# A change to a kernel

A Trainium2 kernel in Tile. Each change is traced through the code before it is run; then its result is given, and at the end why.

## The inputs

The reference program's inputs, by name, type and shape:

~~~text
L0_attn_x: float32 [2, 512, 512]
L0_attn_Wq: float32 [4096, 512]
L0_attn_Wk: float32 [1024, 512]
L0_attn_Wv: float32 [1024, 512]
L0_attn_Wo: float32 [512, 4096]
L0_attn_q_norm_w: float32 [128]
L0_attn_k_norm_w: float32 [128]
L0_ffn_gate_w: int32 [1376, 512]
L0_ffn_gate_s: float32 [1376]
L0_ffn_up_w: int32 [1376, 512]
L0_ffn_up_s: float32 [1376]
L0_ffn_down_w: int32 [512, 1376]
L0_ffn_down_s: float32 [512]
~~~

## The kernel

This version passes the check below. Lines that stand in the diff are not repeated here, as marked.

~~~python
import math
from contextlib import ExitStack
import concourse.bass as bass
import concourse.tile as tile
from concourse import mybir
from concourse.bass import ts
from concourse.masks import make_identity
from concourse._compat import with_exitstack
F32 = mybir.dt.float32
I32 = mybir.dt.int32
AF = mybir.ActivationFunctionType
ALU = mybir.AluOpType
AX = mybir.AxisListType
ENG = mybir.EngineType
P = 128
B, S, DM = 2, 512, 512
H, HKV, HD = 32, 8, 128
G = H // HKV
DFF = 1376
T = B * S
NT = T // P
# ... lines 22 to 52 stand in the diff
    ctx: ExitStack,
    tc: tile.TileContext,
    x: bass.AP,
    xt: bass.AP,
    wqt: bass.AP,
    wkt: bass.AP,
    wvt: bass.AP,
    wot: bass.AP,
    qnw: bass.AP,
    knw: bass.AP,
    gwt: bass.AP,
    gs: bass.AP,
    uwt: bass.AP,
    us: bass.AP,
    dwt: bass.AP,
    ds: bass.AP,
    out: bass.AP,
):
    nc = tc.nc
    PSUM = bass.MemoryType.PSUM
    ctx.enter_context(
        tc.manual_schedule(engines={ENG.PE, ENG.DVE, ENG.Activation, ENG.Pool, ENG.SP})
# ... lines 75 to 96 stand in the diff
    def layernorm(dst, src, name):
        stats = small.tile([P, 6], F32, tag="stats", name=f"stats_{name}")
        nc.vector.bn_stats(stats, src)
        mv = small.tile([P, 2], F32, tag="mv", name=f"mv_{name}")
        nc.vector.bn_aggr(mv, stats)
        ve = small.tile([P, 1], F32, tag="ve", name=f"ve_{name}")
        nc.vector.tensor_scalar_add(ve, mv[:, 1:2], LN_EPS)
# ... lines 104 to 125 stand in the diff
                rhs=x1T[b][:, kc, :],
                start=(kc == 0),
                stop=(kc == NK - 1),
            )
            if kc < NK - 1:
                return
            if name == "g":
                pg = got["pg"]
                gcol = gs_sb[:fw, fc : fc + 1]
                sg = act.tile([P, S], F32, tag="sg", name=f"sg_{fc}_{b}")
                got["sg"] = sg
                nc.scalar.activation(sg[:fw, :], pg[:fw, :], AF.Sigmoid, scale=gcol)
                nc.vector.scalar_tensor_tensor(
                    sg[:fw, :], pg[:fw, :], gcol, sg[:fw, :], ALU.mult, ALU.mult
# ... lines 140 to 147 stand in the diff
                    ALU.mult,
                    ALU.mult,
# ... lines 150 to 172 stand in the diff
    queue = []
# ... lines 174 to 219 stand in the diff
            w_o[g] = wo
            nc.sync.dma_start(wo, wot[ts(g, G * HD), :].rearrange("(h p) c -> p h c", p=P))
# ... lines 222 to 237 stand in the diff
        nc.sync.dma_start(ds_sb, ds.to_broadcast([P, DM]))
        make_identity(nc, ident)
        nc.gpsimd.memset(nhalf, -0.5)
        for h in range(G):
            nc.gpsimd.iota(
                rel[ts(h, Q), :],
                pattern=[[1, S]],
                base=-(S - Q),
                channel_multiplier=-1,
                allow_small_or_imprecise_dtypes=True,
            )
            nc.gpsimd.affine_select(
                out=rel[ts(h, Q), :],
                in_=rel[ts(h, Q), :],
                compare_op=ALU.is_ge,
                fill=NEG_INF,
                base=S - Q,
                pattern=[[-1, S]],
                channel_multiplier=1,
            )
        pr_of = []
        for i in range(NTB):
# ... lines 260 to 266 stand in the diff
                nc.gpsimd.tensor_scalar(
# ... lines 268 to 350 stand in the diff
            got = {}
            def tile_of(a):
                w = i * P + (a + 1) * Q
                if a == 0:
                    got["nmax"] = small.tile([P, NQ], F32, tag="nmax", name=f"nmax_{key}")
                    got["den"] = small.tile([P, NQ], F32, tag="den", name=f"den_{key}")
                sc = ps_s.tile([P, S], F32, tag="sc", name=f"sc_{key}_{a}")
                nc.tensor.matmul(
                    sc[:, :w],
                    lhsT=qTs[u][:, a, :, :],
                    rhs=tiles[g, b][0][:, :w],
                    start=True,
                    stop=True,
                )
                row = pr_of[i][:, a, :w]
                nc.vector.tensor_tensor_reduce(
                    out=row,
                    in0=sc[:, :w],
                    in1=bias[g][:, S - w :],
                    scale=-1.0,
                    scalar=MAX_INIT,
                    op0=ALU.add,
                    op1=ALU.min,
                    accum_out=got["nmax"][:, a : a + 1],
                )
                nc.scalar.activation(
                    row,
                    row,
                    AF.Exp,
                    bias=got["nmax"][:, a : a + 1],
                    scale=-1.0,
                    accum_out=got["den"][:, a : a + 1],
                )
                if a == NQ - 1:
                    qTs.pop(u)
            def divide():
                rden = small.tile([P, NQ], F32, tag="rden", name=f"rden_{key}")
                nc.vector.reciprocal(rden, got["den"])
                for c in range(NQ):
# ... lines 390 to 401 stand in the diff
                for a in range(NQ):
                    nc.tensor.transpose(pt[:, ts(a, P)], pr_of[i][:, a, ts(j, P)], ident)
                if j % 2 == 0:
# ... lines 405 to 416 stand in the diff
                    rhs=prTs.pop((u, j)),
                    start=(j == 0),
# ... lines 419 to 525 stand in the diff
            down += 1
            fw = min(P, DFF - fc * P)
# ... lines 528 to 542 stand in the diff
            )
        z = ffn.tile([P, DM], F32, tag="z", name=f"z_{t}", bufs=2)
        nc.vector.tensor_tensor(z, po, ds_sb, ALU.mult)
        nc.gpsimd.tensor_add(z, z, y[:, t, :])
        o = ffn.tile([P, DM], F32, tag="o", name=f"o_{t}", bufs=2)
        layernorm(o, z, f"b{t}")
        nc.sync.dma_start(out[ts(t, P), :], o)
def kernel(**inputs):
    import numpy as np
    import concourse.bacc as bacc
    from concourse.bass_utils import run_bass_kernel_spmd
    a = {k: np.asarray(v) for k, v in inputs.items()}
    x = a["L0_attn_x"].reshape(T, DM)
    def columns(v):
        padded = np.zeros(NF * P, v.dtype)
        padded[:DFF] = v
        return padded.reshape(NF, P).T
    laid_out = {
        "x": x,
        "xt": x.T,
        "wqt": a["L0_attn_Wq"].T,
        "wkt": a["L0_attn_Wk"].T,
        "wvt": a["L0_attn_Wv"].T,
        "wot": a["L0_attn_Wo"].T,
        "qnw": a["L0_attn_q_norm_w"].reshape(HD, 1),
        "knw": a["L0_attn_k_norm_w"].reshape(HD, 1),
        "gwt": a["L0_ffn_gate_w"].T,
        "gs": columns(a["L0_ffn_gate_s"]),
        "uwt": a["L0_ffn_up_w"].T,
        "us": columns(a["L0_ffn_up_s"]),
        "dwt": a["L0_ffn_down_w"].T,
        "ds": a["L0_ffn_down_s"].reshape(1, DM),
    }
    nc = bacc.Bacc("TRN2", target_bir_lowering=False, num_devices=1)
    arrays, args = {}, []
    for name, v in laid_out.items():
        v = np.ascontiguousarray(v)
        arrays[f"in_{name}_dram"] = v
        args.append(
            nc.dram_tensor(
                f"in_{name}_dram", v.shape, mybir.dt.from_np(v.dtype), kind="ExternalInput"
            ).ap()
        )
    args.append(nc.dram_tensor("out_dram", (T, DM), F32, kind="ExternalOutput").ap())
    with tile.TileContext(nc) as tc:
        post_ln_block(tc, *args)
    r = run_bass_kernel_spmd(nc, [arrays], core_ids=[0])
    return r.results[0]["out_dram"].reshape(B, S, DM)
~~~

## The check

Each version is built for the chip and then run in the instruction-level simulator with its race detector on. The run must end, and the outputs must be finite and agree with the reference within bounds. A version can fail by a data race, a semaphore race, a deadlock, NaN or inf, wrong values, a read of memory that it has not written, or a refusal by the build. The simulator fills memory that was never written with NaN and refuses most reads of bytes that still belong to an earlier tile. Tile gives a tile its slot at its first write; tiles of one tag take their slots in the order in which the code first writes them, while other ready work may be reordered; a deadlock over slots is found when the kernel is built.

## Change 1, to the kernel above

~~~diff
--- before.py
+++ after.py
@@ -22,31 +22,47 @@
 NTB = S // P
 NK = DM // P
 NF = -(-DFF // P)
+NH = NF // 2 + 1
 Q = 32
 NQ = P // Q
+W3 = 3 * HD
+WO = DM // 2
 RMS_EPS = 1e-6
 LN_EPS = 1e-5
 NEG_INF = -1e30
 MAX_INIT = 3e38
-LEAD = 3
+LEAD = 2
 _START = 2 ** (-(2 ** (-(math.log2(H) - 3))))
 SLOPES = [_START * _START**i for i in range(H)]
 MM = 512 * 4 / 2.4e3
 TR = 0.107
-def merge(main, fill):
-    total_m = sum(c for c, _ in main) or 1.0
-    total_f = sum(c for c, _ in fill) or 1.0
-    i = j = 0
-    dm = df = 0.0
-    while i < len(main) or j < len(fill):
-        if j >= len(fill) or (i < len(main) and dm / total_m < df / total_f):
-            c, f = main[i]
-            i += 1
-            dm += c
+def cols(n):
+    return n / 512 * MM
+def merge(*streams):
+    streams = [s for s in streams if s]
+    total = [sum(p[0] for p in s) or 1e-3 for s in streams]
+    done = [0.0] * len(streams)
+    at = [0] * len(streams)
+    last = [0.0] * len(streams)
+    now = 0.0
+    while True:
+        open_ = [k for k, s in enumerate(streams) if at[k] < len(s)]
+        if not open_:
+            return
+        ready = {k: last[k] + streams[k][at[k]][1] for k in open_}
+        due = [k for k in open_ if ready[k] <= now + 1e-6]
+        if due:
+            k = min(due, key=lambda k: (streams[k][at[k]][0] > 0, done[k] / total[k]))
         else:
-            c, f = fill[j]
-            j += 1
-            df += c
+            k = min(open_, key=lambda k: ready[k])
+        cost, _, f = streams[k][at[k]]
+        f()
+        at[k] += 1
+        done[k] += cost
+        now += cost
+        last[k] = now
+def run(pieces):
+    for _, _, f in pieces:
         f()
 @with_exitstack
 def post_ln_block(
@@ -75,22 +91,21 @@
     )
     const = ctx.enter_context(tc.tile_pool(name="const", bufs=1))
     small = ctx.enter_context(tc.tile_pool(name="small", bufs=4))
-    wst = ctx.enter_context(tc.tile_pool(name="wst", bufs=2))
+    xts = ctx.enter_context(tc.tile_pool(name="xts", bufs=B))
+    big = ctx.enter_context(tc.tile_pool(name="big", bufs=3))
     act = ctx.enter_context(tc.tile_pool(name="act", bufs=2))
-    ps_mm = ctx.enter_context(tc.tile_pool(name="ps_mm", bufs=2, space=PSUM))
+    ps_f = ctx.enter_context(tc.tile_pool(name="ps_f", bufs=3, space=PSUM))
     ps_s = ctx.enter_context(tc.tile_pool(name="ps_s", bufs=2, space=PSUM))
     ps_t = ctx.enter_context(tc.tile_pool(name="ps_t", bufs=2, space=PSUM))
-    ps_o = ctx.enter_context(tc.tile_pool(name="ps_o", bufs=2, space=PSUM))
+    ps_o = ctx.enter_context(tc.tile_pool(name="ps_o", bufs=1, space=PSUM))
     y = const.tile([P, NT, DM], F32, tag="y", name="y")
-    xts = ctx.enter_context(tc.tile_pool(name="xts", bufs=B))
     xT = [xts.tile([P, NK, S], F32, tag="xT", name=f"xT_{b}") for b in range(B)]
     x1T = {}
-    hT = {0: const.tile([P, NF, S], F32, tag="hT", name="hT_0")}
     gs_sb = const.tile([P, NF], F32, tag="gs", name="gs_sb")
     us_sb = const.tile([P, NF], F32, tag="us", name="us_sb")
     ds_sb = const.tile([P, DM], F32, tag="ds", name="ds_sb")
     ident = const.tile([P, P], F32, tag="ident", name="ident")
-    nhalf = const.tile([P, G + 1], F32, tag="nhalf", name="nhalf")
+    nhalf = const.tile([P, 2 * (G + 1)], F32, tag="nhalf", name="nhalf")
     rel = const.tile([P, S], F32, tag="rel", name="rel")
     def rsqrt(dst, src, n):
         nc.gpsimd.tensor_tensor(dst, src, nhalf[:, :n], ALU.pow)
@@ -104,22 +119,74 @@
         rstd = small.tile([P, 1], F32, tag="rstd", name=f"rstd_{name}")
         rsqrt(rstd, ve, 1)
         nc.vector.tensor_scalar(dst, src, mv[:, 0:1], rstd, ALU.subtract, ALU.mult)
-    def ffn_up(fc, b):
+    def sums_a(s, a, eng):
+        eng[0].tensor_tensor(s[0], a[1][0], a[1][1], ALU.add)
+        eng[1].tensor_tensor(s[2], a[0][0], a[1][0], ALU.subtract)
+        eng[0].tensor_tensor(s[1], s[0], a[0][0], ALU.subtract)
+        eng[0].tensor_tensor(s[3], a[0][1], s[1], ALU.subtract)
+    def sums_b(t, b, eng):
+        eng[0].tensor_tensor(t[0], b[0][1], b[0][0], ALU.subtract)
+        eng[1].tensor_tensor(t[1], b[1][1], t[0], ALU.subtract)
+        eng[0].tensor_tensor(t[2], b[1][1], b[0][1], ALU.subtract)
+        eng[1].tensor_tensor(t[3], b[1][0], t[1], ALU.subtract)
+    def seven(a, s, b, t, width, name, done, gap):
+        bank = {}
+        plan = [
+            (1, "a", lambda c: a(0, 0, c), lambda c: b(0, 0, c), 0.0),
+            (2, "c", lambda c: a(0, 1, c), lambda c: b(1, 0, c), 0.0),
+            (5, "b", lambda c: s(0, c), lambda c: t(0, c), 0.0),
+            (6, "a", lambda c: s(1, c), lambda c: t(1, c), 0.0),
+            (7, "a", lambda c: s(2, c), lambda c: t(2, c), gap),
+            (4, "a", lambda c: a(1, 1, c), lambda c: t(3, c), gap),
+            (3, "b", lambda c: s(3, c), lambda c: b(1, 1, c), 0.0),
+        ]
+        fresh = {1, 2, 5}
+        def mm(which, k, c, lhs, rhs):
+            if which in fresh and c == 0:
+                bank[k] = ps_f.tile([P, width], F32, tag="f", name=f"p{k}_{name}")
+            nc.tensor.matmul(
+                bank[k],
+                lhsT=lhs(c),
+                rhs=rhs(c),
+                start=(which in fresh and c == 0),
+                stop=(c == 1),
+                skip_group_check=True,
+            )
+            if c == 1:
+                done(which, bank[k])
+        pieces = []
+        for which, k, lhs, rhs, g in plan:
+            for c in range(2):
+                pieces.append(
+                    (
+                        cols(width),
+                        g if c == 0 else 0.0,
+                        lambda which=which, k=k, c=c, lhs=lhs, rhs=rhs: mm(which, k, c, lhs, rhs),
+                    )
+                )
+        return pieces
+    hT = {}
+    stage = {}
+    def ffn_up(n, fc, b):
         f0, fw = fc * P, min(P, DFF - fc * P)
         got = {}
         pieces = []
         def load():
-            for name, src in (("g", gwt), ("u", uwt)):
-                wi = wst.tile([P, NK, P], I32, tag=f"w{name}i", name=f"w{name}i_{fc}_{b}")
+            if not stage:
+                st = big.tile([P, 6, NK, P], F32, tag="w", name="stage")
+                stage["i"] = st.bitcast(I32)
+                stage["f"] = st
+            for k, (name, src) in enumerate((("g", gwt), ("u", uwt))):
+                wi = stage["i"][:, k]
                 nc.sync.dma_start(
                     wi[:, :, :fw], src[:, f0 : f0 + fw].rearrange("(kc p) f -> p kc f", p=P)
                 )
-                wf = wst.tile([P, NK, P], F32, tag=f"w{name}f", name=f"w{name}f_{fc}_{b}")
+                wf = stage["f"][:, 2 + 2 * k + n % 2]
                 nc.gpsimd.tensor_copy(wf[:, :, :fw], wi[:, :, :fw])
                 got[name] = wf
         def mm(name, kc):
             if kc == 0:
-                got["p" + name] = ps_mm.tile([P, S], F32, tag="mm", name=f"p{name}_{fc}_{b}")
+                got["p" + name] = ps_f.tile([P, S], F32, tag="f", name=f"p{name}_{fc}_{b}")
             nc.tensor.matmul(
                 got["p" + name][:fw, :],
                 lhsT=got[name][:, kc, :fw],
@@ -140,8 +207,11 @@
                 )
             else:
                 ucol = us_sb[:fw, fc : fc + 1]
+                half, k = divmod(fc, NH)
+                if (b, half) not in hT:
+                    hT[b, half] = hidden(b, half)
                 nc.vector.scalar_tensor_tensor(
-                    hT[b][:fw, fc, :],
+                    hT[b, half][:fw, k, :],
                     got["pu"][:fw, :],
                     ucol,
                     got["sg"][:fw, :],
@@ -150,23 +220,16 @@
                 )
         for name in ("g", "u"):
             for kc in range(NK):
-                pieces.append((MM, lambda name=name, kc=kc: mm(name, kc)))
+                pieces.append((MM, 0.0, lambda name=name, kc=kc: mm(name, kc)))
         return load, pieces
-    def norm1(t):
-        layernorm(y[:, t, :], y[:, t, :], f"a{t}")
-    def x1_transpose(t):
-        pt = ps_t.tile([P, NK, P], F32, tag="pt", name=f"ptx_{t}")
-        for kc in range(NK):
-            nc.tensor.transpose(pt[:, kc, :], y[:, t, ts(kc, P)], ident)
-        b, i = divmod(t, NTB)
-        if i == 0:
-            x1T[b] = xts.tile([P, NK, S], F32, tag="xT", name=f"x1T_{b}")
-        nc.vector.tensor_copy(x1T[b][:, :, ts(i, P)], pt)
+    def hidden(b, half):
+        pool, tag = (big, "w") if b == 0 else (ffn, f"h{half}")
+        return pool.tile([P, NH, S], F32, tag=tag, name=f"hT_{b}_{half}")
     ups = [(fc, b) for b in range(B) for fc in range(NF)]
     loaded = {}
     def load_up(n):
         if n < len(ups):
-            load, pieces = ffn_up(*ups[n])
+            load, pieces = ffn_up(n, *ups[n])
             load()
             loaded[n] = pieces
     next_up = 0
@@ -174,46 +237,63 @@
     def up_pieces(budget):
         nonlocal next_up, queue
         got, spent = [], 0.0
-        while spent < budget:
+        while spent < budget and (queue or next_up < len(ups)):
             if not queue:
-                queue = loaded.pop(next_up)
                 n = next_up
                 next_up += 1
-                c0, f0 = queue[-1]
-                def last(f0=f0, n=n):
-                    f0()
+                queue = list(range(2 * NK))
+                owner["n"] = n
+            n, k = owner["n"], queue.pop(0)
+            def piece(n=n, k=k):
+                loaded[n][k][2]()
+                if k == 2 * NK - 1:
+                    loaded.pop(n)
                     load_up(n + 2)
-                queue[-1] = (c0, last)
-            got.append(queue.pop(0))
-            spent += got[-1][0]
+            got.append((MM, 0.0, piece))
+            spent += MM
         return got
+    owner = {}
+    def x1_transpose(t):
+        b, i = divmod(t, NTB)
+        pt = ps_t.tile([P, NK, P], F32, tag="pt", name=f"ptx_{t}")
+        for kc in range(NK):
+            nc.tensor.transpose(pt[:, kc, :], y[:, t, ts(kc, P)], ident)
+        if i == 0:
+            x1T[b] = xts.tile([P, NK, S], F32, tag="xT", name=f"x1T_{b}")
+        nc.vector.tensor_copy(x1T[b][:, :, ts(i, P)], pt)
+    def norm_pieces(t):
+        return [
+            (0.0, 1.5, lambda: layernorm(y[:, t, :], y[:, t, :], f"a{t}")),
+            (4 * TR, 4.0, lambda: x1_transpose(t)),
+        ]
     with ExitStack() as att:
         xp = att.enter_context(tc.tile_pool(name="xp", bufs=1))
         wpool = att.enter_context(tc.tile_pool(name="wpool", bufs=2))
-        kvp = att.enter_context(tc.tile_pool(name="kvp", bufs=4))
-        qp = att.enter_context(tc.tile_pool(name="qp", bufs=LEAD + 2))
+        kvp = att.enter_context(tc.tile_pool(name="kvp", bufs=3))
+        qp = att.enter_context(tc.tile_pool(name="qp", bufs=2 * LEAD + 2))
         soft = att.enter_context(tc.tile_pool(name="soft", bufs=2))
-        tmp = att.enter_context(tc.tile_pool(name="tmp", bufs=2))
+        tmp = att.enter_context(tc.tile_pool(name="tmp", bufs=1))
         qw = xp.tile([P, 1], F32, tag="qw", name="qw")
         kw = xp.tile([P, 1], F32, tag="kw", name="kw")
-        w_q, w_kv, w_o, bias = {}, {}, {}, {}
-        def load_q(g, split):
-            wq = wpool.tile([P, NK, G * HD], F32, tag="wq", name=f"wq_{g}")
-            w_q[g] = wq
-            src = wqt[:, ts(g, G * HD)].rearrange("(kc p) c -> p kc c", p=P)
+        sx = [xp.tile([P, 4, 2, 2, P], F32, tag=f"sx{b}", name=f"sx_{b}") for b in range(B)]
+        t_o = xp.tile([P, 4, 2, WO], F32, tag="to", name="t_o")
+        w_qkv, w_o, bias = {}, {}, {}
+        t_q = {}
+        def load_qkv(g, split):
+            w = big.tile([P, NK, 2, W3], F32, tag="w", name=f"w_{g}")
+            w_qkv[g] = w
+            src = wqt[:, ts(g, G * HD)].rearrange("(kc p) (n c) -> p kc n c", p=P, n=2)
             if split:
                 for kc in range(NK):
-                    nc.sync.dma_start(wq[:, kc, :], src[:, kc, :])
-                    nc.sync.dma_start(xT[0][:, kc, :], xt[ts(kc, P), :S])
+                    nc.sync.dma_start(w[:, kc, :, : 2 * HD], src[:, kc])
+                    nc.scalar.dma_start(xT[0][:, kc, :], xt[ts(kc, P), :S])
             else:
-                nc.sync.dma_start(wq, src)
-        def load_kv(g):
-            wkv = wpool.tile([P, NK, 2 * HD], F32, tag="wkv", name=f"wkv_{g}")
-            w_kv[g] = wkv
-            for j, src in enumerate((wkt, wvt)):
+                for n in range(2):
+                    nc.sync.dma_start(w[:, :, n, : 2 * HD], src[:, :, n, :])
+            for n, other in enumerate((wkt, wvt)):
                 nc.sync.dma_start(
-                    wkv[:, :, ts(j, HD)],
-                    src[:, ts(g, HD)].rearrange("(kc p) c -> p kc c", p=P),
+                    w[:, :, n, 2 * HD :],
+                    other[:, ts(g, HD)].rearrange("(kc p) c -> p kc c", p=P),
                 )
         def load_o(g):
             wo = wpool.tile([P, G, DM], F32, tag="wo", name=f"wo_{g}")
@@ -222,16 +302,16 @@
         units = [(g, b, i) for g in range(HKV - 2) for b in range(B) for i in range(NTB)]
         units += [(g, b, i) for b in range(B) for g in (HKV - 2, HKV - 1) for i in range(NTB)]
         NU = len(units)
-        load_q(0, True)
-        load_kv(0)
-        nc.sync.dma_start(qw, qnw)
-        nc.sync.dma_start(kw, knw)
+        pairs = units[::2]
+        NP = len(pairs)
+        load_qkv(0, True)
+        nc.scalar.dma_start(qw, qnw)
+        nc.scalar.dma_start(kw, knw)
         for kc in range(NK):
-            nc.sync.dma_start(xT[1][:, kc, :], xt[ts(kc, P), S:])
+            nc.scalar.dma_start(xT[1][:, kc, :], xt[ts(kc, P), S:])
         load_o(0)
         nc.sync.dma_start(y, x.rearrange("(t p) c -> p t c", p=P))
-        load_q(1, False)
-        load_kv(1)
+        load_qkv(1, False)
         load_o(1)
         nc.sync.dma_start(gs_sb, gs)
         nc.sync.dma_start(us_sb, us)
@@ -260,7 +340,24 @@
             pr = xp.tile([P, NQ, (i + 1) * P], F32, tag=f"pr{i}", name=f"pr{i}")
             nc.vector.memset(pr, 0.0)
             pr_of.append(pr)
-        nc.vector.tensor_scalar_mul(qw, qw, 1.0 / math.sqrt(HD))
+        def x_blocks(b):
+            v = xT[b].rearrange("p kc (q r c) -> p kc q r c", q=2, r=2)
+            return [[v[:, 2 * k : 2 * k + 2, :, r, :] for k in range(2)] for r in range(2)]
+        def make_sx(b, eng):
+            sums_a([sx[b][:, k] for k in range(4)], x_blocks(b), eng)
+        def make_tq(g, eng=None):
+            t = big.tile([P, 4, 2, W3], F32, tag="w", name=f"tq_{g}")
+            w = w_qkv[g]
+            blocks = [[w[:, 2 * r : 2 * r + 2, n, :] for n in range(2)] for r in range(2)]
+            sums_b([t[:, k] for k in range(4)], blocks, eng or (nc.vector, nc.gpsimd))
+            t_q.clear()
+            t_q[g] = t
+        def make_to(g):
+            w = w_o[g]
+            blocks = [
+                [w[:, 2 * r : 2 * r + 2, n * WO : (n + 1) * WO] for n in range(2)] for r in range(2)
+            ]
+            sums_b([t_o[:, k] for k in range(4)], blocks, (nc.vector, nc.gpsimd))
         def make_bias(g):
             bg = soft.tile([P, S], F32, tag="bias", name=f"bias_{g}")
             for h in range(G):
@@ -268,83 +365,128 @@
                     bg[ts(h, Q), :], rel[ts(h, Q), :], SLOPES[g * G + h], 1.0, ALU.mult, ALU.mult
                 )
             bias[g] = bg
-        make_bias(0)
-        tiles, qTs, ns, prs, prTs, pos, aTs = {}, {}, {}, {}, {}, {}, {}
-        def project(u, home=(ps_mm, "mm")):
-            g, b, i = u
-            t = b * NTB + i
-            key = f"{g}_{t}"
-            ps = {}
-            def mm(name, kc):
-                w = w_q[g] if name == "pq" else w_kv[g]
-                if kc == 0:
-                    ps[name] = home[0].tile([P, w.shape[2]], F32, tag=home[1], name=f"{name}_{key}")
-                nc.tensor.matmul(
-                    ps[name],
-                    lhsT=xT[b][:, kc, ts(i, P)],
-                    rhs=w[:, kc, :],
-                    start=(kc == 0),
-                    stop=(kc == NK - 1),
-                )
-                if kc < NK - 1:
-                    return
-                if name == "pq":
-                    ps["sq"] = tmp.tile([P, G + 1, HD], F32, tag="sq", name=f"sq_{key}")
-                    nc.scalar.activation(
-                        ps["sq"][:, :G, :], ps["pq"].rearrange("p (h d) -> p h d", h=G), AF.Square
+        tiles, qTs, cs, prTs, pos, aTs = {}, {}, {}, {}, {}, {}
+        def project(p, plain):
+            g, b, i = pairs[p]
+            c = tmp.tile([P, 2, 2, W3], F32, tag="c", name=f"c_{p}", bufs=2)
+            cs[p] = c
+            w = w_qkv[g]
+            if plain:
+                pieces = []
+                bank = {}
+                def mm(r, n, kc):
+                    if kc == 0:
+                        bank[0] = ps_f.tile([P, W3], F32, tag="f", name=f"pp_{p}_{r}_{n}")
+                    nc.tensor.matmul(
+                        bank[0],
+                        lhsT=xT[b][:, kc, ts(i + r, P)],
+                        rhs=w[:, kc, n, :],
+                        start=(kc == 0),
+                        stop=(kc == NK - 1),
                     )
+                    if kc == NK - 1:
+                        if n == 0:
+                            nc.scalar.copy(c[:, r, n, :], bank[0])
+                        else:
+                            nc.vector.tensor_copy(c[:, r, n, :], bank[0])
+                for r in range(2):
+                    for n in range(2):
+                        for kc in range(NK):
+                            pieces.append(
+                                (cols(W3), 0.0, lambda r=r, n=n, kc=kc: mm(r, n, kc))
+                            )
+                return pieces
+            def done(which, bank):
+                if which == 1:
+                    nc.scalar.copy(c[:, 0, 0, :], bank)
+                elif which == 2:
+                    nc.vector.tensor_tensor(c[:, 0, 0, :], bank, c[:, 0, 0, :], ALU.add)
+                elif which == 5:
+                    got["b"] = bank
+                elif which == 6:
+                    nc.scalar.copy(c[:, 0, 1, :], bank)
+                elif which == 7:
+                    nc.scalar.copy(c[:, 1, 1, :], bank)
+                elif which == 4:
+                    nc.vector.tensor_tensor(c[:, 1, 1, :], got["b"], c[:, 1, 1, :], ALU.add)
+                    nc.scalar.copy(c[:, 1, 0, :], bank)
                 else:
-                    finish()
-            def finish():
-                pq = ps["pq"].rearrange("p (h d) -> p h d", h=G)
-                pkv = ps["pkv"].rearrange("p (h d) -> p h d", h=2)
-                sq = ps["sq"]
+                    nc.vector.tensor_tensor(c[:, 0, 1, :], bank, c[:, 0, 1, :], ALU.add)
+            got = {}
+            return seven(
+                lambda r, k, ch: xT[b][:, 2 * k + ch, ts(i + r, P)],
+                lambda k, ch: sx[b][:, k, ch, i // 2, :],
+                lambda r, n, ch: w[:, 2 * r + ch, n, :],
+                lambda k, ch: t_q[g][:, k, ch, :],
+                W3,
+                f"q{p}",
+                done,
+                1.2,
+            )
+        def heads(p):
+            g, b, i = pairs[p]
+            c = cs[p].rearrange("p r n w -> p r (n w)")
+            got = {}
+            def square():
                 if i == 0:
                     tiles[g, b] = (
                         kvp.tile([P, S], F32, tag="kT", name=f"kT_{g}_{b}"),
                         kvp.tile([P, NTB, HD], F32, tag="v", name=f"v_{g}_{b}"),
                     )
-                nc.scalar.activation(sq[:, G, :], pkv[:, 0, :], AF.Square)
-                nc.scalar.copy(tiles[g, b][1][:, i, :], pkv[:, 1, :])
-                ms = small.tile([P, G + 1], F32, tag="ms", name=f"ms_{key}")
-                nc.vector.tensor_reduce(ms, sq, AX.X, ALU.add)
+                sq = tmp.tile([P, 2, G + 1, HD], F32, tag="sq", name=f"sq_{p}")
+                got["sq"] = sq
+                for r in range(2):
+                    nc.scalar.activation(
+                        sq[:, r].rearrange("p h d -> p (h d)"), c[:, r, : 5 * HD], AF.Square
+                    )
+            def root():
+                ms = small.tile([P, 2, G + 1], F32, tag="ms", name=f"ms_{p}")
+                nc.vector.tensor_reduce(ms, got["sq"], AX.X, ALU.add)
                 nc.vector.tensor_scalar(ms, ms, 1.0 / HD, RMS_EPS, ALU.mult, ALU.add)
-                inv = small.tile([P, G + 1], F32, tag="inv", name=f"inv_{key}")
-                rsqrt(inv, ms, G + 1)
-                n = tmp.tile([P, G + 1, HD], F32, tag="n", name=f"n_{key}")
-                ps["inv"], ps["n"] = inv, n
-                ns[u] = ps
-            pieces = [(MM, lambda kc=kc: mm("pq", kc)) for kc in range(NK)]
-            pieces += [(MM / 2, lambda kc=kc: mm("pkv", kc)) for kc in range(NK)]
-            return pieces
-        def normalize_qk(u):
-            g, b, i = u
-            ps = ns[u]
-            pq = ps["pq"].rearrange("p (h d) -> p h d", h=G)
-            pkv = ps["pkv"].rearrange("p (h d) -> p h d", h=2)
-            n, inv = ps["n"], ps["inv"]
-            nc.vector.tensor_tensor(
-                n[:, :G, :], pq, inv[:, :G].unsqueeze(2).to_broadcast([P, G, HD]), ALU.mult
-            )
-            nc.vector.tensor_scalar_mul(n[:, G, :], pkv[:, 0, :], inv[:, G : G + 1])
-        def transpose_qk(u):
-            g, b, i = u
-            n = ns.pop(u)["n"]
-            kT = tiles[g, b][0]
-            ptq = ps_t.tile([P, G, P], F32, tag="pt", name=f"ptq_{g}_{b}_{i}")
-            for h in range(G):
-                nc.tensor.transpose(ptq[:, h, :], n[:, h, :], ident)
-            qT = qp.tile([P, NQ, G, Q], F32, tag="qT", name=f"qT_{g}_{b}_{i}")
-            qTs[u] = qT
-            nc.scalar.activation(
-                qT,
-                ptq.rearrange("p h (a r) -> p a h r", a=NQ),
-                AF.Copy,
-                scale=qw,
-            )
-            ptk = ps_t.tile([P, P], F32, tag="pt", name=f"ptk_{g}_{b}_{i}")
-            nc.tensor.transpose(ptk, n[:, G, :], ident)
-            nc.vector.tensor_scalar_mul(kT[:, ts(i, P)], ptk, kw)
+                inv = small.tile([P, 2, G + 1], F32, tag="inv", name=f"inv_{p}")
+                rsqrt(
+                    inv.rearrange("p r h -> p (r h)"),
+                    ms.rearrange("p r h -> p (r h)"),
+                    2 * (G + 1),
+                )
+                got["inv"] = inv
+            def scale(r):
+                n = got["sq"][:, r]
+                nc.gpsimd.tensor_tensor(
+                    n,
+                    c[:, r, : 5 * HD].rearrange("p (h d) -> p h d", h=G + 1),
+                    got["inv"][:, r].unsqueeze(2).to_broadcast([P, G + 1, HD]),
+                    ALU.mult,
+                )
+                nc.gpsimd.tensor_copy(tiles[g, b][1][:, i + r, :], c[:, r, 5 * HD :])
+            def transpose(r):
+                n = got["sq"][:, r]
+                key = f"{g}_{b}_{i + r}"
+                ptq = ps_t.tile([P, G, P], F32, tag="pt", name=f"ptq_{key}")
+                for h, k in enumerate((0, 1, 3, 4)):
+                    nc.tensor.transpose(ptq[:, h, :], n[:, k, :], ident)
+                qT = qp.tile([P, NQ, G, Q], F32, tag="qT", name=f"qT_{key}")
+                qTs[g, b, i + r] = qT
+                nc.scalar.activation(
+                    qT, ptq.rearrange("p h (a r) -> p a h r", a=NQ), AF.Copy, scale=qw
+                )
+            def transpose_k():
+                ptk = ps_t.tile([P, 2, P], F32, tag="pt", name=f"ptk_{p}")
+                for r in range(2):
+                    nc.tensor.transpose(ptk[:, r, :], got["sq"][:, r, 2, :], ident)
+                nc.vector.tensor_scalar_mul(
+                    tiles[g, b][0][:, i * P : (i + 2) * P], ptk.rearrange("p r c -> p (r c)"), kw
+                )
+                cs.pop(p)
+            return [
+                (0.0, 0.9, square),
+                (0.0, 1.7, root),
+                (0.0, 1.7, lambda: scale(0)),
+                (0.0, 1.0, lambda: scale(1)),
+                (4 * TR, 1.5, lambda: transpose(0)),
+                (4 * TR, 0.7, lambda: transpose(1)),
+                (2 * TR, 0.7, transpose_k),
+            ]
         def scores(u):
             g, b, i = u
             key = f"{g}_{b}_{i}"
@@ -390,12 +532,15 @@
                     wc = i * P + (c + 1) * Q
                     rc = pr_of[i][:, c, :wc]
                     nc.gpsimd.tensor_scalar(rc, rc, rden[:, c : c + 1], 1.0, ALU.mult, ALU.mult)
-            cost = [max(2 * TR, (i * P + (a + 1) * Q) / S * MM) for a in range(NQ)]
-            return [(cost[a], lambda a=a: tile_of(a)) for a in range(NQ)], (0.0, divide)
-        def transposes(u):
+            cost = [max(0.14, cols(i * P + (a + 1) * Q)) for a in range(NQ)]
+            pieces = [
+                (cost[a], 0.0 if a == 0 else 0.6, lambda a=a: tile_of(a)) for a in range(NQ)
+            ]
+            return pieces + [(0.0, 1.8, divide)]
+        def attend(u):
             g, b, i = u
             key = f"{g}_{b}_{i}"
-            def block(j):
+            def transpose(j):
                 prT = soft.tile([P, S], F32, tag="prT", name=f"prT_{key}_{j}", bufs=NTB + 1)
                 prTs[u, j] = prT
                 pt = ps_t.tile([P, S], F32, tag="pt", name=f"pt_{key}_{j}")
@@ -405,12 +550,9 @@
                     nc.scalar.copy(prT, pt)
                 else:
                     nc.vector.tensor_copy(prT, pt)
-            return [(4 * TR, lambda j=j: block(j)) for j in range(i + 1)]
-        def values(u):
-            g, b, i = u
-            def block(j):
+            def values(j):
                 if j == 0:
-                    pos[u] = ps_o.tile([P, S], F32, tag="po", name=f"pa_{g}_{b}_{i}")
+                    pos[u] = ps_o.tile([P, S], F32, tag="po", name=f"pa_{key}")
                 nc.tensor.matmul(
                     pos[u],
                     lhsT=tiles[g, b][1][:, j, :],
@@ -419,107 +561,133 @@
                     stop=(j == i),
                 )
                 if j == i:
-                    aT = soft.tile([P, G, P], F32, tag="aT", name=f"aT_{g}_{b}_{i}")
-                    aTs[u] = aT
+                    p, r = divmod(units.index(u), 2)
+                    if r == 0:
+                        aTs[p] = soft.tile([P, 2, G, P], F32, tag="aT", name=f"aT_{p}")
                     nc.scalar.copy(
-                        aT.rearrange("p h (a r) -> p a h r", a=NQ),
+                        aTs[p][:, r].rearrange("p h (a r) -> p a h r", a=NQ),
                         pos.pop(u).rearrange("p (a h r) -> p a h r", a=NQ, h=G),
                     )
-            return [(MM, lambda j=j: block(j)) for j in range(i + 1)]
-        def project_out(u):
-            g, b, i = u
+            pieces = [(4 * TR, 0.5 if j else 0.0, lambda j=j: transpose(j)) for j in range(i + 1)]
+            pieces += [(MM, 0.9 if j == 0 else 0.0, lambda j=j: values(j)) for j in range(i + 1)]
+            return pieces
+        def project_out(p):
+            g, b, i = pairs[p]
             t = b * NTB + i
             got = {}
-            def mm(h):
-                if h == 0:
-                    got["po"] = ps_o.tile([P, DM], F32, tag="po", name=f"po_{g}_{t}")
-                nc.tensor.matmul(
-                    got["po"],
-                    lhsT=aTs[u][:, h, :],
-                    rhs=w_o[g][:, h, :],
-                    start=(h == 0),
-                    stop=(h == G - 1),
-                )
-                if h == G - 1:
-                    nc.vector.tensor_tensor(y[:, t, :], y[:, t, :], got["po"], ALU.add)
-                    aTs.pop(u)
-            return [(MM, lambda h=h: mm(h)) for h in range(G)]
-        def run(pieces):
-            for _, f in pieces:
-                f()
-        def qk_pieces(u):
-            return [(0.0, lambda: normalize_qk(u)), (5 * TR, lambda: transpose_qk(u))]
-        homes = [(ps_mm, "mm"), (ps_s, "sc"), (ps_o, "po")]
-        for n in range(LEAD):
-            run(project(units[n], homes[n]))
-            if n > 0:
-                run(qk_pieces(units[n - 1]))
-        run(qk_pieces(units[LEAD - 1])[:1])
-        started = {}
+            def a_blocks():
+                a = aTs[p]
+                return [[a[:, r, 2 * k : 2 * k + 2, :] for k in range(2)] for r in range(2)]
+            def prepare():
+                got["s"] = tmp.tile([P, 4, 2, P], F32, tag="so", name=f"so_{p}")
+                sums_a([got["s"][:, k] for k in range(4)], a_blocks(), (nc.gpsimd, nc.vector))
+            def add(r, n, bank):
+                cell = y[:, t + r, n * WO : (n + 1) * WO]
+                nc.vector.tensor_tensor(cell, cell, bank, ALU.add)
+            def done(which, bank):
+                if which == 1:
+                    add(0, 0, bank)
+                elif which == 2:
+                    add(0, 0, bank)
+                elif which == 5:
+                    add(1, 1, bank)
+                elif which == 6:
+                    add(0, 1, bank)
+                elif which == 7:
+                    add(1, 1, bank)
+                elif which == 4:
+                    add(1, 0, bank)
+                else:
+                    add(0, 1, bank)
+                    aTs.pop(p)
+            pieces = seven(
+                lambda r, k, ch: aTs[p][:, r, 2 * k + ch, :],
+                lambda k, ch: got["s"][:, k, ch, :],
+                lambda r, n, ch: w_o[g][:, 2 * r + ch, n * WO : (n + 1) * WO],
+                lambda k, ch: t_o[:, k, ch, :],
+                WO,
+                f"o{p}",
+                done,
+                1.2,
+            )
+            return prepare, pieces
+        make_sx(0, (nc.gpsimd, nc.gpsimd))
+        make_tq(0, (nc.vector, nc.vector))
+        nc.vector.tensor_scalar_mul(qw, qw, 1.0 / math.sqrt(HD))
+        make_bias(0)
+        run(project(0, True))
+        merge(project(1, False), heads(0))
+        make_sx(1, (nc.gpsimd, nc.gpsimd))
+        made_q, made_o = 0, None
+        after = heads(1)
+        out_of = {}
         for s in range(NU + 2):
-            main, fill = [], []
+            p = s // 2
             cur = units[s] if s < NU else None
             prev = units[s - 1] if 0 < s <= NU else None
-            old = units[s - 2] if 1 < s else None
-            ahead = units[s + LEAD] if s + LEAD < NU else None
+            streams = []
             if cur is not None:
                 g, b, i = cur
                 if b == 0 and i == 0 and g + 1 < HKV:
                     make_bias(g + 1)
-            if ahead is not None and ahead[1] == 0 and ahead[2] == 0 and ahead[0] > 1:
-                load_q(ahead[0], False)
-                load_kv(ahead[0])
-            if old is not None and old[1] == 0 and old[2] == 0 and old[0] > 1:
-                load_o(old[0])
-            if s == 0:
-                main.append((0.0, lambda: None))
-                fill.append(qk_pieces(units[LEAD - 1])[1])
-            sc, divide = scores(cur) if cur is not None else ([], None)
-            tr = transposes(prev) if prev is not None else []
-            va = values(prev) if prev is not None else []
-            while sc or tr:
-                if sc:
-                    main.append(sc.pop(0))
-                if tr:
-                    main.append(tr.pop(0))
-            main += va[:1]
-            if divide is not None:
-                main.append(divide)
-            main += va[1:]
-            if s == NU:
-                fill += up_pieces(3.0)
-            if ahead is not None:
-                fill += project(ahead)
-            if old is not None:
-                out_p = project_out(old)
-                fill += out_p[:2]
-                if ahead is not None:
-                    fill.append(qk_pieces(ahead)[0])
-                fill += out_p[2:]
-            elif ahead is not None:
-                fill.append(qk_pieces(ahead)[0])
-            if ahead is not None:
-                fill.append(qk_pieces(ahead)[1])
-            if s >= 3:
-                done = units[s - 3]
-                if done[0] == HKV - 1:
-                    t = done[1] * NTB + done[2]
-                    norm1(t)
-                    fill += [(4 * TR, lambda t=t: x1_transpose(t))]
-            if s == NU - 6:
-                load_up(0)
-                load_up(1)
-            if ahead is None and s >= NU - 2:
-                fill += up_pieces(6.0)
-            merge(main, fill)
-        norm1(NT - 1)
+                streams.append(scores(cur))
+            if prev is not None:
+                main = attend(prev)
+                if s % 2 == 0:
+                    out_of[p - 1] = project_out(p - 1)
+                    main.append((0.0, 0.9, out_of[p - 1][0]))
+                streams.append(main)
+            if s % 2 == 0:
+                if p >= 1:
+                    go, bo, io = pairs[p - 1]
+                    if go != made_o:
+                        made_o = go
+                        streams.append([(0.0, 0.5, lambda go=go: make_to(go))])
+                if s == 0:
+                    streams.append(after)
+                if p + LEAD < NP:
+                    gq, bq, iq = pairs[p + LEAD]
+                    streams.append(project(p + LEAD, False))
+                    after = heads(p + LEAD)
+                else:
+                    after = []
+            else:
+                if after:
+                    streams.append(after)
+                if p >= 1:
+                    streams.append(out_of.pop(p - 1)[1])
+                    go, bo, io = pairs[p - 1]
+                    if (go, bo, io) == (go, 1, 2) and go + 2 < HKV:
+                        pass
+                if p + 1 + LEAD < NP:
+                    gq, bq, iq = pairs[p + 1 + LEAD]
+                    if gq != made_q:
+                        made_q = gq
+                        streams.append([(0.0, 2.0, lambda gq=gq: make_tq(gq))])
+            if s % 2 == 1:
+                if p + 1 + LEAD < NP:
+                    gq, bq, iq = pairs[p + 1 + LEAD]
+                    if bq == 0 and iq == 0 and gq + 1 < HKV and gq >= 1:
+                        streams.append([(0.0, 6.0, lambda gq=gq: load_qkv(gq + 1, False))])
+                if p >= 2:
+                    gl, bl, il = pairs[p - 2]
+                    if il == 2 and bl == 1 and gl + 2 < HKV:
+                        streams.append([(0.0, 0.0, lambda gl=gl: load_o(gl + 2))])
+            if s % 2 == 0 and p >= 2 and pairs[p - 2][0] == HKV - 1:
+                g0, b0, i0 = pairs[p - 2]
+                for r in range(2):
+                    streams.append(norm_pieces(b0 * NTB + i0 + r))
+            if p + LEAD >= NP and s >= NU - 4:
+                if not loaded:
+                    load_up(0)
+                    load_up(1)
+                streams.append(up_pieces(9.0 if s % 2 == 0 else 2.5))
+            merge(*streams)
     ffn = ctx.enter_context(tc.tile_pool(name="ffn", bufs=1))
-    hT[1] = ffn.tile([P, NF, S], F32, tag="hT1", name="hT_1")
     wd = ffn.tile([P, NF, DM], F32, tag="wd", name="wd")
-    run(up_pieces(3.0))
-    x1_transpose(NT - 1)
+    merge(up_pieces(12.0), norm_pieces(NT - 2), norm_pieces(NT - 1))
     down = 0
-    while next_up < len(ups):
+    while queue or next_up < len(ups):
         run(up_pieces(2 * NK * MM))
         if down < NF:
             fc = down
@@ -528,15 +696,15 @@
             wi = ffn.tile([P, DM], I32, tag="wdi", name=f"wdi_{fc}", bufs=2)
             nc.sync.dma_start(wi[:fw, :], dwt[fc * P : fc * P + fw, :])
             nc.gpsimd.tensor_copy(wd[:fw, fc, :], wi[:fw, :])
-    run(queue)
     for t in range(NT):
         b, i = divmod(t, NTB)
-        po = ps_o.tile([P, DM], F32, tag="po", name=f"pd_{t}")
+        po = ps_f.tile([P, DM], F32, tag="f", name=f"pd_{t}")
         for fc in range(NF):
             fw = min(P, DFF - fc * P)
+            half, k = divmod(fc, NH)
             nc.tensor.matmul(
                 po,
-                lhsT=hT[b][:fw, fc, ts(i, P)],
+                lhsT=hT[b, half][:fw, k, ts(i, P)],
                 rhs=wd[:fw, fc, :],
                 start=(fc == 0),
                 stop=(fc == NF - 1),
~~~

### Trace

1. Hunks in order.
 - Constants: NH = 11//2+1 = 6, W3 = 384, WO = 256, LEAD = 2; `merge` takes timed streams.
 - Pools: `big` (3 slots, tag "w") replaces `wst`; PSUM is ps_f 3, ps_s 2, ps_t 2, ps_o 1; `hT` leaves const; `nhalf` is 10 wide.
 - `sums_a`, `sums_b` and `seven` are added. `ffn_up` uses one `stage` tile, `hidden` splits hT in halves, and `up_pieces` is lazy.
 - Attention: `load_qkv`, `make_sx`, `make_tq`, `make_to`, `project`, `heads`, `attend`, paired `project_out`, and a new loop over s. The down projection uses tag "f".

2. Algebra of `seven`. s0=A10+A11, s1=s0-A00, s2=A00-A10, s3=A01-s1. t0=B01-B00, t1=B11-t0, t2=B11-B01, t3=B10-t1. Bank "a" holds P1, then P1+P6 = U2, then U2+P7 = U3, then U3 + A11·t3. Since t3 is the negative of the usual fourth sum, that last value is C10. Bank "b" holds P5, then P5+P3.
 In `project`: c00 = P1+P2; c01 = U2+(P5+P3); c11 = P5+U3, where `got["b"]` is read at which==4, before product 3 adds; c10 = bank a. All four are correct. `project_out` adds P1 and P2 to (0,0), P5 and U3 to (1,1), U2 and P5+P3 to (0,1), and C10 to (1,0). Signs agree.

3. Is accumulation legal after `stop` and a read? Products 6, 7, 4 and 3 have `start` false. The Trainium skill (PSUM) says `last_mm` has no effect, the bits stay set until the next `first_mm` in that bank, and a synchronised read in mid-group is allowed. Each tile owns a bank, and Tile orders matmuls after the ACT/DVE reads. `skip_group_check=True` covers the group check.

4. PSUM slots. 3+2+2+1 = 8 banks; the widest tile is 512 fp32, one bank. In `seven`, c is read by `done` before b is first written, so at most two banks are live after each piece. At s=61, 63 and 65 `up_pieces` interleaves: it holds one open pg or pu, since pg's readers are emitted at kc=3. Peaks are a, c, pu or a, b, pu, which is three. Slot demand never needs a release by later code. ps_o now serves only `values`, one unit at a time.

5. Operand layout. x view: column = 256q+128r+c, so tile i+r has q=i//2, matching `sx[b][:, k, ch, i // 2, :]`. A c row is q0 q1 k | q2 q3 v. `enumerate((0, 1, 3, 4))` picks q, index 2 is k, `5 * HD :` is v. The squares cover 640 columns and `ms` is [P,2,5], flattened to 10; `nhalf` is memset over all 10. GpSimd operands are all SBUF; DVE additions have one PSUM input each.

6. `big` slots. Each tile: w 4·2·384·4 = 12288, tq 12288, stage 6·4·128·4 = 12288, hT 6·512·4 = 12288. First writes: w_0, w_1, tq_0. At s=3, p=1, pairs[4] has g=1: tq_1 needs a slot, and the last g=0 project (pair 3) was emitted at s=2. Then w_2 takes the second freed slot. The tail pairs run 6,6,7,7,6,6,7,7: w_6, w_7 and one tq are live; each tq follows the last project of its predecessor. Names tq_6 and tq_7 recur; whether the builder objects to a repeated name is not shown, and the slot logic is by tag. At s=60 all projects (last at s=58) are out: stage, hT_0_0, hT_0_1 fill three slots.

7. Are values lost by timing in `merge`? Within a stream order holds. `t_q` is changed only at odd s, `project` runs only at even s, so the lookup `t_q[g]` finds its key. `make_to` at even s lies between the `project_out` of odd s-1 and s+1; both w_o tiles stay loaded for 6 and 7. load_o(g+2) comes at p=m+2 for pair m, whose output ran at s=2m+3, before s=2m+5.

8. Rotating tiles. c has 2 bufs: at s=0 heads(1) reads c_1 while c_2 takes c_0's slot, heads(0) having been merged. sq has 1: the previous heads ends before the next square. qT has 6: at s=2m-3 units 2m-3 to 2m+1 make five. kT/v reuse after three groups at s=2m'+9, last read at 2m'+4. aT has 2: aTs[p] first written at 2p+1, last read 2p+3, aTs[p+2] at 2p+5. `so` is written at 2p+2, read 2p+3, rewritten 2p+4. `prepare` follows the second `values` copy in its own stream.

9. Loop ends. s=64: project_out(31) is built; s=65 pops it. Norms: t0,t1 at s=56, after pair 26's output at s=55; t2,t3 at s=58; t4,t5 at s=64; t6,t7 after the loop. Equal delays resolve to the lower index, so t even creates x1T before t odd writes. Its slot is freed by the last projects.

10. FFN. `up_pieces` gives 11+3 pieces three times = 42 within the loop, so n ≤ 5, b = 0, before `ffn` exists. Then 15 more reach n=7. b=1 begins at n=11, when `ffn` is defined. The 119 left in chunks of 8 or 9 give at least 14 trips, enough for 11 wd chunks. fc=10: fw=96, half 1, k=4, written and read `:fw`. Stage: int regions 0–1, float regions 2–5 by n%2; load n+2 is emitted after n's last matmul.

11. Space in bytes, padding to 32. const 21184, small 1408, xts 16384, big 36864, act 4096: 79936. xp 64+16384+8192+20480 = 45120; wpool 16384; kvp 12288; qp 12288; soft 4096+10240+8192 = 22528; tmp 12288+5120+4096 = 21504. Total 210048. The Trainium skill (SBUF) leaves about 208 KiB, a margin of about 2,800. It fits, tightly. The ffn phase is far smaller.

12. Engine patterns. `sums_a` on x has at most three free dims, kc stride 512 and q stride 256, within every row. DVE inputs all start at partition 0, so quadrants agree. `make_sx(1)` precedes the first b=1 project at s=0.

13. Weighing: no fault was followed to a failure. What remains open is the repeated tq names and the margin of about 2,800 bytes. The riskiest new access is the accumulation into bank "a" after it was read, closed by `start=(which in fresh and c == 0)` with one bank per tile and Tile's ordering. The forecast is that the version passes.

Verdict before the run: it passes the check (chance of passing: 84 in 100).

### Result

The version passed the check. It also gave the right result on a Trainium2 chip.

## Why change 1 passed

A near version deadlocked:

~~~text
DeadlockException: Deadlock detected!
Tile c_1_215 (needed by I-219, InstTensorCopy from kernel.py::401) is waiting for a slot of tag 'c' of pool 'tmp' (bufs=1); all of that tag's slots are held by c_0_190.
If the tiles on a line above must be live at the same time, raise bufs= for their tag or give some of them another tag.
  line 755, in kernel: with tile.TileContext(nc) as tc:
~~~

From that version to this one:

~~~diff
--- before.py
+++ after.py
@@ -369,5 +369,5 @@
         def project(p, plain):
             g, b, i = pairs[p]
-            c = tmp.tile([P, 2, 2, W3], F32, tag="c", name=f"c_{p}")
+            c = tmp.tile([P, 2, 2, W3], F32, tag="c", name=f"c_{p}", bufs=2)
             cs[p] = c
             w = w_qkv[g]
~~~

The weakest place is the prologue line `merge(project(1, False), heads(0))`. `project` creates `c_1`, while `heads(0)` still has to read `c_0`.

Each projection piece costs `cols(W3)`, 0.64. The second, called at 0.64 and ending at 1.28, completes product 1 and emits the first write of `c_1`, `nc.scalar.copy(c[:, 0, 0, :], bank)`. By then nothing of `heads(0)` has been emitted; `square` follows at 1.28. `root` is not due before 2.98, and both `scale` calls, the last readers of `c_0`, come later still. So the emitted order needs both tiles at once.

The near version had one slot. Its message says `c_1_215` waits for tag `c` of pool `tmp` (bufs=1), held by `c_0_190`. The only differing line is the allocation, and `bufs=2` removes that wait. The rule is the stated one that a tile takes its slot at its first write, together with the message. Why the builder could not run the later readers of `c_0` first is not printed; likely it keeps the emitted order under `manual_schedule`.

The same overlap recurs at s=0, where `heads(1)` and `project(2, False)` share a merge. From s=1 on, heads and projections alternate, so two slots suffice.

The second slot costs 6144 bytes, and the recounted total of 210048 still leaves about 2,800.

The trace in hindsight. The forecast was right. Step 8 decided the point: it gives `c` two slots and overlaps `c_1` with `c_2` at s=0. It passes over the earlier and equally binding overlap, `c_0` with `c_1` in `merge(project(1, False), heads(0))`, which is the one the near version's message names. The recounts of 42, 15 and 119 up pieces and of 210048 bytes hold. The result settles two open doubts: the repeated names `tq_6` and `tq_7` are accepted, and the space fits. It also shows that accumulating into bank "a" after a read gives right values, on the chip as well. No step rested on a left-out line.

To carry over. When a merge interleaves the producer of a rotating tile with the reader of the previous one, walk the emission times from the prologue on, and count the tiles whose last read comes after the next tile's first write, plus that next tile. Compare that count with the tag's `bufs`.
